# Limiting how many row gathers the GpSimd queue keeps outstanding

A Trainium2 kernel in raw Bass, reviewed for correctness before it was run.

## The reference

~~~python
import numpy as np
import jax
import jax.numpy as jnp
def _softmax(x, axis=-1):
    return jax.nn.softmax(x, axis=axis)
def _gelu(x):
    return jax.nn.gelu(x, approximate=True)
def _silu(x):
    return jax.nn.silu(x)
def _sigmoid(x):
    return jax.nn.sigmoid(x)
def _layernorm(x, axis=-1, eps=1e-05):
    m = jnp.mean(x, axis=axis, keepdims=True)
    v = jnp.var(x, axis=axis, keepdims=True)
    return (x - m) / jnp.sqrt(v + eps)
def _scatter_add(tgt, idx, src, axis=0):
    return tgt.at[idx].add(src)
def _segment_sum(src, seg, n):
    return jax.ops.segment_sum(src, seg, n)
kernel_name = 'mk_dlrm_tower_d1_rec_r8_0105bd'
def setup_inputs(seed: int=0):
    np.random.seed(seed)
    _w = jnp.asarray
    def _rec_inputs():
        import jax
        import jax.numpy as jnp
        _tk = jax.random.key(seed)
        dense_ctx = jax.random.normal(jax.random.fold_in(_tk, 190), (2048, 16), jnp.float32)
        ids = jnp.stack([jax.random.randint(jax.random.fold_in(_tk, 200 + f), (2048,), 0, v, jnp.int32) for f, v in enumerate([1000, 1250, 1000, 12500, 1000, 125000, 12500, 1000, 1000, 12500, 12500, 1000, 125000, 1000, 125000, 1250, 125000, 1250, 1000, 1250, 1000, 125000, 125000, 1000, 12500, 125000, 1000, 12500, 1250, 12500, 1250, 1000, 1000, 1000, 1000, 1250, 1000, 1250, 1000, 1250])], axis=1)
        tbl_0 = 0.05 * jax.random.normal(jax.random.fold_in(_tk, 500 + 0), (1000, 32), jnp.float32)
        tbl_1 = 0.05 * jax.random.normal(jax.random.fold_in(_tk, 500 + 1), (1250, 32), jnp.float32)
        tbl_2 = 0.05 * jax.random.normal(jax.random.fold_in(_tk, 500 + 2), (1000, 32), jnp.float32)
        tbl_3 = 0.05 * jax.random.normal(jax.random.fold_in(_tk, 500 + 3), (12500, 32), jnp.float32)
        tbl_4 = 0.05 * jax.random.normal(jax.random.fold_in(_tk, 500 + 4), (1000, 32), jnp.float32)
        tbl_5 = 0.05 * jax.random.normal(jax.random.fold_in(_tk, 500 + 5), (125000, 32), jnp.float32)
        tbl_6 = 0.05 * jax.random.normal(jax.random.fold_in(_tk, 500 + 6), (12500, 32), jnp.float32)
        tbl_7 = 0.05 * jax.random.normal(jax.random.fold_in(_tk, 500 + 7), (1000, 32), jnp.float32)
        tbl_8 = 0.05 * jax.random.normal(jax.random.fold_in(_tk, 500 + 8), (1000, 32), jnp.float32)
        tbl_9 = 0.05 * jax.random.normal(jax.random.fold_in(_tk, 500 + 9), (12500, 32), jnp.float32)
        tbl_10 = 0.05 * jax.random.normal(jax.random.fold_in(_tk, 500 + 10), (12500, 32), jnp.float32)
        tbl_11 = 0.05 * jax.random.normal(jax.random.fold_in(_tk, 500 + 11), (1000, 32), jnp.float32)
        tbl_12 = 0.05 * jax.random.normal(jax.random.fold_in(_tk, 500 + 12), (125000, 32), jnp.float32)
        tbl_13 = 0.05 * jax.random.normal(jax.random.fold_in(_tk, 500 + 13), (1000, 32), jnp.float32)
        tbl_14 = 0.05 * jax.random.normal(jax.random.fold_in(_tk, 500 + 14), (125000, 32), jnp.float32)
        tbl_15 = 0.05 * jax.random.normal(jax.random.fold_in(_tk, 500 + 15), (1250, 32), jnp.float32)
        tbl_16 = 0.05 * jax.random.normal(jax.random.fold_in(_tk, 500 + 16), (125000, 32), jnp.float32)
        tbl_17 = 0.05 * jax.random.normal(jax.random.fold_in(_tk, 500 + 17), (1250, 32), jnp.float32)
        tbl_18 = 0.05 * jax.random.normal(jax.random.fold_in(_tk, 500 + 18), (1000, 32), jnp.float32)
        tbl_19 = 0.05 * jax.random.normal(jax.random.fold_in(_tk, 500 + 19), (1250, 32), jnp.float32)
        tbl_20 = 0.05 * jax.random.normal(jax.random.fold_in(_tk, 500 + 20), (1000, 32), jnp.float32)
        tbl_21 = 0.05 * jax.random.normal(jax.random.fold_in(_tk, 500 + 21), (125000, 32), jnp.float32)
        tbl_22 = 0.05 * jax.random.normal(jax.random.fold_in(_tk, 500 + 22), (125000, 32), jnp.float32)
        tbl_23 = 0.05 * jax.random.normal(jax.random.fold_in(_tk, 500 + 23), (1000, 32), jnp.float32)
        tbl_24 = 0.05 * jax.random.normal(jax.random.fold_in(_tk, 500 + 24), (12500, 32), jnp.float32)
        tbl_25 = 0.05 * jax.random.normal(jax.random.fold_in(_tk, 500 + 25), (125000, 32), jnp.float32)
        tbl_26 = 0.05 * jax.random.normal(jax.random.fold_in(_tk, 500 + 26), (1000, 32), jnp.float32)
        tbl_27 = 0.05 * jax.random.normal(jax.random.fold_in(_tk, 500 + 27), (12500, 32), jnp.float32)
        tbl_28 = 0.05 * jax.random.normal(jax.random.fold_in(_tk, 500 + 28), (1250, 32), jnp.float32)
        tbl_29 = 0.05 * jax.random.normal(jax.random.fold_in(_tk, 500 + 29), (12500, 32), jnp.float32)
        tbl_30 = 0.05 * jax.random.normal(jax.random.fold_in(_tk, 500 + 30), (1250, 32), jnp.float32)
        tbl_31 = 0.05 * jax.random.normal(jax.random.fold_in(_tk, 500 + 31), (1000, 32), jnp.float32)
        tbl_32 = 0.05 * jax.random.normal(jax.random.fold_in(_tk, 500 + 32), (1000, 32), jnp.float32)
        tbl_33 = 0.05 * jax.random.normal(jax.random.fold_in(_tk, 500 + 33), (1000, 32), jnp.float32)
        tbl_34 = 0.05 * jax.random.normal(jax.random.fold_in(_tk, 500 + 34), (1000, 32), jnp.float32)
        tbl_35 = 0.05 * jax.random.normal(jax.random.fold_in(_tk, 500 + 35), (1250, 32), jnp.float32)
        tbl_36 = 0.05 * jax.random.normal(jax.random.fold_in(_tk, 500 + 36), (1000, 32), jnp.float32)
        tbl_37 = 0.05 * jax.random.normal(jax.random.fold_in(_tk, 500 + 37), (1250, 32), jnp.float32)
        tbl_38 = 0.05 * jax.random.normal(jax.random.fold_in(_tk, 500 + 38), (1000, 32), jnp.float32)
        tbl_39 = 0.05 * jax.random.normal(jax.random.fold_in(_tk, 500 + 39), (1250, 32), jnp.float32)
        _rk = jax.random.fold_in(_tk, 7)
        W_top1 = 0.0354441 * jax.random.normal(jax.random.fold_in(_tk, 801), (796, 512), jnp.float32)
        W_top2 = 0.0441942 * jax.random.normal(jax.random.fold_in(_tk, 802), (512, 256), jnp.float32)
        W_top3 = 0.0625 * jax.random.normal(jax.random.fold_in(_tk, 803), (256, 1), jnp.float32)
        b_top1 = jnp.zeros((512,), jnp.float32)
        b_top2 = jnp.zeros((256,), jnp.float32)
        return (dense_ctx, ids, tbl_0, tbl_1, tbl_2, tbl_3, tbl_4, tbl_5, tbl_6, tbl_7, tbl_8, tbl_9, tbl_10, tbl_11, tbl_12, tbl_13, tbl_14, tbl_15, tbl_16, tbl_17, tbl_18, tbl_19, tbl_20, tbl_21, tbl_22, tbl_23, tbl_24, tbl_25, tbl_26, tbl_27, tbl_28, tbl_29, tbl_30, tbl_31, tbl_32, tbl_33, tbl_34, tbl_35, tbl_36, tbl_37, tbl_38, tbl_39, W_top1, b_top1, W_top2, b_top2, W_top3)
    dense_ctx, ids, tbl_0, tbl_1, tbl_2, tbl_3, tbl_4, tbl_5, tbl_6, tbl_7, tbl_8, tbl_9, tbl_10, tbl_11, tbl_12, tbl_13, tbl_14, tbl_15, tbl_16, tbl_17, tbl_18, tbl_19, tbl_20, tbl_21, tbl_22, tbl_23, tbl_24, tbl_25, tbl_26, tbl_27, tbl_28, tbl_29, tbl_30, tbl_31, tbl_32, tbl_33, tbl_34, tbl_35, tbl_36, tbl_37, tbl_38, tbl_39, W_top1, b_top1, W_top2, b_top2, W_top3 = _rec_inputs()
    def _L0_rec_setup():
        import jax, jax.numpy as jnp
        import numpy as np
        NUM_FIELDS = 40
        _I_IDX, _J_IDX = np.triu_indices(NUM_FIELDS, k=1)
        key = jax.random.key(seed)
        k1, k2 = jax.random.split(key)
        batch, num_fields, embed_dim = (1024, NUM_FIELDS, 32)
        num_interactions = num_fields * (num_fields - 1) // 2
        embeddings = jax.random.normal(k1, (batch, num_fields, embed_dim), dtype=jnp.float32)
        W = jax.random.normal(k2, (num_interactions, embed_dim, embed_dim), dtype=jnp.float32)
        return {'embeddings': embeddings, 'W': W}
    _L0_rec_all = _L0_rec_setup()
    _L0_rec_in = {k: v for k, v in _L0_rec_all.items() if k in ('W',)}
    del _L0_rec_all
    return {'dense_ctx': dense_ctx, 'ids': ids, 'tbl_0': tbl_0, 'tbl_1': tbl_1, 'tbl_2': tbl_2, 'tbl_3': tbl_3, 'tbl_4': tbl_4, 'tbl_5': tbl_5, 'tbl_6': tbl_6, 'tbl_7': tbl_7, 'tbl_8': tbl_8, 'tbl_9': tbl_9, 'tbl_10': tbl_10, 'tbl_11': tbl_11, 'tbl_12': tbl_12, 'tbl_13': tbl_13, 'tbl_14': tbl_14, 'tbl_15': tbl_15, 'tbl_16': tbl_16, 'tbl_17': tbl_17, 'tbl_18': tbl_18, 'tbl_19': tbl_19, 'tbl_20': tbl_20, 'tbl_21': tbl_21, 'tbl_22': tbl_22, 'tbl_23': tbl_23, 'tbl_24': tbl_24, 'tbl_25': tbl_25, 'tbl_26': tbl_26, 'tbl_27': tbl_27, 'tbl_28': tbl_28, 'tbl_29': tbl_29, 'tbl_30': tbl_30, 'tbl_31': tbl_31, 'tbl_32': tbl_32, 'tbl_33': tbl_33, 'tbl_34': tbl_34, 'tbl_35': tbl_35, 'tbl_36': tbl_36, 'tbl_37': tbl_37, 'tbl_38': tbl_38, 'tbl_39': tbl_39, 'W_top1': W_top1, 'b_top1': b_top1, 'W_top2': W_top2, 'b_top2': b_top2, 'W_top3': W_top3, 'L0_rec_W': _L0_rec_in['W']}
def reference(dense_ctx, ids, tbl_0, tbl_1, tbl_2, tbl_3, tbl_4, tbl_5, tbl_6, tbl_7, tbl_8, tbl_9, tbl_10, tbl_11, tbl_12, tbl_13, tbl_14, tbl_15, tbl_16, tbl_17, tbl_18, tbl_19, tbl_20, tbl_21, tbl_22, tbl_23, tbl_24, tbl_25, tbl_26, tbl_27, tbl_28, tbl_29, tbl_30, tbl_31, tbl_32, tbl_33, tbl_34, tbl_35, tbl_36, tbl_37, tbl_38, tbl_39, W_top1, b_top1, W_top2, b_top2, W_top3, L0_rec_W):
    import jax
    import jax.numpy as jnp
    def _L0_rec_ref(embeddings, W):
        import jax, jax.numpy as jnp
        import numpy as np
        NUM_FIELDS = 40
        _I_IDX, _J_IDX = np.triu_indices(NUM_FIELDS, k=1)
        vi = embeddings[:, _I_IDX, :]
        vj = embeddings[:, _J_IDX, :]
        return jnp.einsum('bke,kef,bkf->bk', vi, W, vj)
    e = jnp.stack([tbl_0[ids[:, 0]], tbl_1[ids[:, 1]], tbl_2[ids[:, 2]], tbl_3[ids[:, 3]], tbl_4[ids[:, 4]], tbl_5[ids[:, 5]], tbl_6[ids[:, 6]], tbl_7[ids[:, 7]], tbl_8[ids[:, 8]], tbl_9[ids[:, 9]], tbl_10[ids[:, 10]], tbl_11[ids[:, 11]], tbl_12[ids[:, 12]], tbl_13[ids[:, 13]], tbl_14[ids[:, 14]], tbl_15[ids[:, 15]], tbl_16[ids[:, 16]], tbl_17[ids[:, 17]], tbl_18[ids[:, 18]], tbl_19[ids[:, 19]], tbl_20[ids[:, 20]], tbl_21[ids[:, 21]], tbl_22[ids[:, 22]], tbl_23[ids[:, 23]], tbl_24[ids[:, 24]], tbl_25[ids[:, 25]], tbl_26[ids[:, 26]], tbl_27[ids[:, 27]], tbl_28[ids[:, 28]], tbl_29[ids[:, 29]], tbl_30[ids[:, 30]], tbl_31[ids[:, 31]], tbl_32[ids[:, 32]], tbl_33[ids[:, 33]], tbl_34[ids[:, 34]], tbl_35[ids[:, 35]], tbl_36[ids[:, 36]], tbl_37[ids[:, 37]], tbl_38[ids[:, 38]], tbl_39[ids[:, 39]]], axis=1)
    z = _L0_rec_ref(e, L0_rec_W)
    z = z.reshape(z.shape[0], -1)
    h = jnp.concatenate([z, dense_ctx], axis=1)
    h = jnp.maximum(h @ W_top1 + b_top1, 0.0)
    h = jnp.maximum(h @ W_top2 + b_top2, 0.0)
    y = h @ W_top3
    return y
_drawn_inputs = setup_inputs
def setup_inputs(seed=0):
    import zlib
    import numpy as np
    out = dict(_drawn_inputs(seed))
    spreads = {'b_top1': (0.0, 0.1), 'b_top2': (0.0, 0.1)}
    factors = {}
    for name, (base, spread) in spreads.items():
        noise = np.random.default_rng([zlib.crc32(name.encode()), seed]).standard_normal(out[name].shape)
        drawn = base * np.exp(spread * noise) if base else spread * noise
        out[name] = jnp.asarray(drawn.astype(out[name].dtype))
    for name, factor in factors.items():
        out[name] = (out[name] * factor).astype(out[name].dtype)
    return out
~~~

## The kernel before

This version passed the check below.

~~~python
import math
from contextlib import ExitStack
import numpy as np
import concourse.bass as bass
from concourse import mybir
F32 = mybir.dt.float32
BF16 = mybir.dt.bfloat16
I32 = mybir.dt.int32
I16 = mybir.dt.int16
ACT = mybir.ActivationFunctionType
ALU = mybir.AluOpType
PART = 128
BATCH, FIELDS, EMB, DENSE = 2048, 40, 32, 16
HID1, HID2 = 512, 256
CHUNK = 512
CHUNKS = BATCH // CHUNK
Q = PART // EMB
GROUPS = FIELDS // Q
GATHERS = CHUNK // EMB
PAIRS = FIELDS * (FIELDS - 1) // 2
PER_KT = EMB // Q
DENSE_ROW = Q * (PER_KT - 1)
M1, M2 = HID1 // PART, HID2 // PART
MIXES = ((0, 1, 1, 1), (0, 0, 0, 1), (1, 1, 0, 0))
def plan_quads():
    quads = []
    for p in range(GROUPS // 2):
        c, g = 2 * p, 2 * p + 1
        mix = [("mix", p, k) for k in range(len(MIXES))]
        both = [[(0, g, ("group", c)), (1, g, mix[2]), (2, c, mix[1]), (3, c, mix[1])],
                [(0, c, ("group", g)), (1, c, mix[0]), (3, g, ("group", g)), (2, g, mix[2])]]
        of_c = [[(r, c, ("group", other)) for r in range(Q)] for other in range(c)]
        of_g = [[(r, g, ("group", other)) for r in range(Q)] for other in range(c)]
        quads += of_c + of_g[:2] + both + of_g[2:]
    return quads
def fields_of(tile):
    if tile[0] == "group":
        return [tile[1] * Q + q for q in range(Q)]
    return [(2 * tile[1] + side) * Q + q for q, side in enumerate(MIXES[tile[2]])]
def groups_in(tile):
    return {field // Q for field in fields_of(tile)}
QUAD = plan_quads()
QUADS = len(QUAD)
TOTAL = CHUNKS * QUADS
KT = -(-QUADS // PER_KT)
assert QUADS % PER_KT < PER_KT and {frozenset((g * Q + r, f)) for quad in QUAD for r, g, tile in quad for f in fields_of(tile)
                                    if f != g * Q + r} == {frozenset((a, b)) for b in range(FIELDS) for a in range(b)}
def groups_of(n):
    return {g for g in range(GROUPS) for _, moving, tile in QUAD[n] if g == moving or g in groups_in(tile)}
def mixed_of(n):
    return next((tile[1] for _, _, tile in QUAD[n] if tile[0] == "mix"), None)
def first_quad(g):
    return next(n for n in range(QUADS) if g in groups_of(n))
def last_quad(g):
    return [n for n in range(QUADS) if g in groups_of(n)][-1]
MIXED = [[n for n in range(QUADS) if mixed_of(n) == p] for p in range(GROUPS // 2)]
ROW_SLOTS, ET_SLOTS, PROD_SLOTS, IDS_SLOTS = 4, 14, 3, 3
PAIR_BANKS = 3
TRANSPOSE_AHEAD = 1
LOADS = [(0, 3), (3, 10), (10, 21), (21, 36), (36, QUADS)]
LAYERS = [(KT, M1), (M1, M2), (M2, 1)]
MLP_OUTS = M1 + M2 + 1
MLP_STEPS = [(layer_, m_, k_) for layer_, (ins_, outs_) in enumerate(LAYERS)
             for m_ in range(outs_) for k_ in range(ins_)]
def mlp_out(layer, m):
    return sum(outs for _, outs in LAYERS[:layer]) + m
HOT_ROWS = 1000
HOT_FIELDS = [0, 2, 4, 7, 8, 11, 13, 18, 20, 23, 26, 31, 32, 33, 34, 36]
PERM = HOT_FIELDS + [f for f in range(FIELDS) if f not in HOT_FIELDS]
HOT_GROUPS = len(HOT_FIELDS) // Q
HOT_COUNT = (4, 4, 4, 4)
HOTS = [(t, g) for t in range(CHUNKS) for g in range(HOT_COUNT[t])]
GATHERED = [(t, g) for t in range(CHUNKS) for g in range(HOT_COUNT[t], GROUPS)]
UNITS, PARTS_OF = 8, 3
HOT_SLOTS = 4
SPLITS = [(g, part) for g in range(HOT_GROUPS) for part in range(PARTS_OF - 1)]
def batches(t, steps):
    tiles = {}
    for step in steps:
        tiles.setdefault(step[1:4], []).append(step)
    made = []
    for at, tile in enumerate(tiles.values()):
        if t == CHUNKS - 1:
            starts = list(range(0, len(tile) - (at == 0), 2))
        else:
            starts = list(range(0, len(tile) - 1, 2)) if HOT_COUNT[t + 1] < HOT_GROUPS else [0, 4] if at < 2 else [0]
        made += [tile[a:b] for a, b in zip(starts, starts[1:] + [len(tile)])]
    return made
CYCLES = [(0,)] + [(at, at + 1) for at in range(1, TOTAL - 1, 2)] + [(TOTAL - 1,)]
def plan_sides():
    sides = {at: [] for at in range(TOTAL)}
    for h, at in ((2, 0), (3, 2)):
        for u in range(UNITS):
            sides[at + u // HOT_SLOTS].append(("hot", h, u))
    own = HOT_COUNT[0]
    units = [("hot", h, u) for h in range(own, own + HOT_COUNT[1]) for u in range(UNITS)]
    for k, unit in enumerate(units):
        sides[UNITS_FROM + k // 3 * 4 + k % 3].append(unit)
    for t in range(1, CHUNKS):
        steps = batches(t, [("mlp", t - 1) + step for step in MLP_STEPS])
        hots = [h for h, (t_, _) in enumerate(HOTS) if t_ == t + 1]
        twos = range(t * QUADS + 1, (t + 1) * QUADS, 2)
        blocks = []
        for batch in steps:
            blocks.append(batch)
            if batch[-1][2] == 0 and batch[-1][3] < len(hots) and batch[-1][4] == KT - 1:
                blocks += [(hots[batch[-1][3]], u) for u in range(0, UNITS, 2)]
        assert len(blocks) <= len(twos)
        for at, block in zip(twos, blocks):
            if isinstance(block, tuple):
                h, u = block
                sides[at].append(("hot", h, u))
                sides[at + 1].append(("hot", h, u + 1))
            else:
                sides[at] += block
    for k, n in enumerate(EARLY_AT):
        sides[(CHUNKS - 1) * QUADS + n].append(("mlp", CHUNKS - 1, 0, 0, k))
    return sides
UNITS_FROM = 7
EARLY_AT = (41, 41, 43, 45, 47)
SIDES = plan_sides()
def plan_look_ups():
    parts = {at: [] for at in range(TOTAL)}
    spread = 0
    for at, items in SIDES.items():
        for kind, *step in items:
            if kind == "hot":
                for part in range(PARTS_OF):
                    if HOTS[step[0]][0] == 1:
                        parts[UNITS_FROM + spread // 9 * 4 + max(0, spread % 9 - 1) // 2].append((*step, part))
                        spread += 1
                    else:
                        parts[at].append((*step, part))
    return parts
LOOK_UPS = plan_look_ups()
EARLY = [("mlp", CHUNKS - 1, 0, 0, k) for k in range(len(EARLY_AT))]
def by_scalar(h, u):
    t, g = HOTS[h]
    return [g > 1 and u == 5, ((h - HOT_COUNT[0]) * UNITS + u) % 3 > 0, u % 2 == 1][min(t, 2)]
def made_until(h, u, scalar):
    return sum(by_scalar(h_, u_) == scalar for h_ in range(len(HOTS)) for u_ in range(UNITS) if (h_, u_) <= (h, u))
MADE_AHEAD = 4
MAKES = {at: [] for at in range(TOTAL)}
MAKES[0] = [(2, u) for u in range(HOT_SLOTS, UNITS)]
for unit in range(UNITS):
    MAKES[3 if by_scalar(3, unit) else 1 + unit // HOT_SLOTS].append((3, unit))
for side_at, items in SIDES.items():
    for item in items:
        if item[0] == "hot" and HOTS[item[1]][0] > 1:
            MAKES[side_at - MADE_AHEAD].append(item[1:])
        elif item[0] == "hot" and HOTS[item[1]][0] == 1:
            MAKES[side_at - (2 if by_scalar(*item[1:]) else 4)].append(item[1:])
def steps_of(at):
    return [item for item in SIDES[at] if item[0] == "mlp"]
def use_of(item):
    return ("hot", item[1]) if item[0] == "hot" else ("mlp", item[1], mlp_out(item[2], item[3]))
USES = list(dict.fromkeys([("hot", 0), ("hot", 1)] + [use_of(item) for at in SIDES for item in SIDES[at]]))
USE_BEFORE = dict(zip(USES[1:], USES))
LAST_MADE = {unit[0]: at for at, made in MAKES.items() for unit in made}
IDS_AT = {}
for later in range(IDS_SLOTS + 2, len(HOTS)):
    IDS_AT.setdefault(LAST_MADE[later - IDS_SLOTS] + 2, []).append(later)
MIXED_AT = {t * QUADS + first_quad(2 * p + 1) - (2 if p == 0 else 0): (t, p) for t in range(CHUNKS) for p in range(GROUPS // 2)
            if (t, p) != (0, 0)}
FIRST_MIXES = [(0, 0, 0, 1), (0, 1, 0, 3), (0, 2, 2, 4), (1, 0, 1, 2), (1, 0, 2, 4), (1, 1, 3, 4), (1, 2, 0, 2)]
assert all({q for side_, k_, a, b in FIRST_MIXES if (side_, k_) == (side, k) for q in range(a, b)} ==
           {q for q in range(Q) if MIXES[k][q] == side} for side in range(2) for k in range(len(MIXES)))
PARTS_AT = list(range(GATHERS))
TWO_WORK, STEP_WORK, UNIT_WORK, PRODUCT_WORK = 4.25, 0.86, 0.62, 1.15
FIRST_AHEAD, LAST_AHEAD = 23, 6
def plan_work():
    now, halves, begins = 0, [], []
    for cycle in CYCLES:
        items = [item[0] for at in cycle for item in SIDES[at]]
        end = now + TWO_WORK * len(cycle) / 2 + STEP_WORK * items.count("mlp") + UNIT_WORK * items.count("hot")
        end = max(end, now + 2 * len(cycle) * PRODUCT_WORK)
        begins += [now, end - 3 * PRODUCT_WORK][:len(cycle)]
        halves += [now + 1.5 * PRODUCT_WORK, now + 2.5 * PRODUCT_WORK, end - PRODUCT_WORK, end][:2 * len(cycle)]
        now = end
    return halves, begins
def plan_gathers():
    _, begins = plan_work()
    needed = [begins[t * QUADS + first_quad(g) - TRANSPOSE_AHEAD] - LAST_AHEAD for t, g in GATHERED]
    due, now = [], -FIRST_AHEAD
    while len(due) < GATHERS * len(GATHERED):
        pace, k = min(((needed[k] - now) / (GATHERS * (k + 1) - len(due)), k) for k in range(len(due) // GATHERS, len(GATHERED)))
        due += [now + pace * i for i in range(GATHERS * (k + 1) - len(due))]
        now = needed[k]
    return due
HALVES_DONE, GATHERS_DUE = plan_work()[0], plan_gathers()
def halves_due(k, m):
    return sum(done <= GATHERS_DUE[k * GATHERS + m] for done in HALVES_DONE)
def units_due(k, m):
    return math.floor(2 * UNITS * (1 + GATHERS_DUE[k * GATHERS + m] / (FIRST_AHEAD - 5)))
def wait(engine, semaphore, count):
    if count > 0:
        engine.wait_ge(semaphore, count)
def hots_until(t, g):
    return HOTS.index((t, g)) + 1
def gathered_until(t, g):
    return sum(h <= (t, g) for h in GATHERED)
def build(nc, ids, bases, table, hot_ids, hot_table, dense, wt, w1, b1, w2, b2, w3, out):
    ctx = ExitStack()
    with ctx:
        def sb(name, shape, dt=F32):
            return ctx.enter_context(nc.sbuf_tensor(name, shape, dt))
        def sem(name):
            return ctx.enter_context(nc.semaphore(name))
        weights = sb("weights", [PART, QUADS, PART])
        rows = sb("rows", [PART, ROW_SLOTS, CHUNK])
        eT = sb("eT", [PART, ET_SLOTS + len(MIXES), CHUNK])
        prods = sb("prods", [PART, PROD_SLOTS, Q, CHUNK])
        zs = sb("zs", [PART, 2, KT, CHUNK])
        h1s = sb("h1s", [PART, M1, CHUNK])
        h2s = sb("h2s", [PART, M2, CHUNK])
        y_s = sb("y_s", [PART, CHUNK // Q])
        w1s = sb("w1s", [PART, KT, HID1])
        w2s = sb("w2s", [PART, M1, HID2])
        w3s = sb("w3s", [PART, M2])
        b1s = sb("b1s", [PART, M1])
        b2s = sb("b2s", [PART, M2])
        idx = sb("idx", [PART, GROUPS, CHUNKS, GATHERS], I32)
        base = sb("base", [PART, GROUPS], I32)
        dense_s = sb("dense_s", [DENSE, CHUNK])
        ids16 = sb("ids16", [PART, IDS_SLOTS, Q, CHUNK], I16)
        code = sb("code", [PART, UNITS], I32)
        minus_code = sb("minus_code", [PART, UNITS])
        ones = sb("ones", [PART, 1])
        hot = sb("hot", [PART, HOT_SLOTS, Q, CHUNK], BF16)
        parts = sb("parts", [PART, HOT_GROUPS, PARTS_OF, Q * UNITS * EMB], BF16)
        select = sb("select", [PART, EMB + DENSE_ROW])
        place = sb("place", [DENSE, Q, EMB])
        tps = ctx.enter_context(nc.psum_tensor("tps", [PART, PAIR_BANKS, 2, CHUNK], F32))
        zps = ctx.enter_context(nc.psum_tensor("zps", [PART, CHUNK], F32))
        mlp_ps = ctx.enter_context(nc.psum_tensor("mlp_ps", [PART, CHUNK], F32))
        spare = zs[:, :, :, :].rearrange("p a k c -> p (a k c)")
        group_cols = Q * UNITS * EMB
        raw_parts = [spare[:, g * group_cols:(g + 1) * group_cols] for g in range(HOT_GROUPS)]
        part_of = [[parts[:, g, part, :] for part in range(PARTS_OF)] for g in range(HOT_GROUPS)]
        between_banks = [mlp_ps[:, :]] * MLP_OUTS
        last_banks = [mlp_ps[:, :]] + [tps[:, at // 2, at % 2, :] for at in range(MLP_OUTS - 1)]
        ids_loaded = sem("ids_loaded")
        ids_based = sem("ids_based")
        rows_gathered = [sem(f"rows_gathered{s}") for s in range(ROW_SLOTS)]
        w_loaded = [sem(f"w_loaded{s}") for s in range(len(LOADS))]
        hot_ids_loaded = [sem(f"hot_ids_loaded{s}") for s in range(IDS_SLOTS)]
        hot_table_loaded = [sem(f"hot_table_loaded{g}") for g in range(HOT_GROUPS)]
        rounded = sem("rounded")
        remainder = sem("remainder")
        hot_made_dve = sem("hot_made_dve")
        hot_made_act = sem("hot_made_act")
        codes_turned = sem("codes_turned")
        distances = sem("distances")
        hot_used = sem("hot_used")
        hot_drained = sem("hot_drained")
        code_built = sem("code_built")
        consts_built = sem("consts_built")
        place_built = sem("place_built")
        mlp_loaded = sem("mlp_loaded")
        dense_loaded = sem("dense_loaded")
        transposed = sem("transposed")
        mixed = sem("mixed")
        mixed_first = sem("mixed_first")
        t_filled = sem("t_filled")
        multiplied = sem("multiplied")
        reduced = sem("reduced")
        z_drained = sem("z_drained")
        mlp_filled = sem("mlp_filled")
        mlp_drained = sem("mlp_drained")
        y_stored = sem("y_stored")
        gather_order = list(dict.fromkeys(g for _, g in GATHERED))
        def based_at(g):
            return gather_order.index(g) + 1
        def slot_free(engine, k):
            if k >= ET_SLOTS:
                t, g = divmod(k - ET_SLOTS, GROUPS)
                engine.wait_ge(multiplied, 2 * (t * QUADS + last_quad(g) + 1))
        def slot_of(t, g):
            return (t * GROUPS + g) % ET_SLOTS
        def group_there(engine, t, g):
            if g < HOT_COUNT[t]:
                engine.wait_ge(hot_drained, hots_until(t, g))
            else:
                engine.wait_ge(transposed, gathered_until(t, g))
        def groups_there(engine, t, n):
            for g in sorted(groups_of(n)):
                if first_quad(g) == n:
                    group_there(engine, t, g)
        block = ctx.enter_context(nc.Block())
        @block.sync
        def _(sp):
            def load_ids(h):
                t, g = HOTS[h]
                if h >= IDS_SLOTS:
                    wait(sp, hot_made_dve, made_until(h - IDS_SLOTS, UNITS - 1, False))
                    wait(sp, hot_made_act, made_until(h - IDS_SLOTS, UNITS - 1, True))
                sp.dma_start(ids16[:, h % IDS_SLOTS].rearrange("p q c -> p (q c)"),
                             hot_ids[0, g, t].partition_broadcast(PART)).then_inc(hot_ids_loaded[h % IDS_SLOTS], 16)
            def load_dense(t):
                wait(sp, reduced, (t - 1) * QUADS + PER_KT * (KT - 1) + 1)
                sp.dma_start(dense_s[:, :], dense[:, t * CHUNK:(t + 1) * CHUNK]).then_inc(dense_loaded, 16)
            def load_weights(a, b):
                for (from_, to), loaded in list(zip(LOADS, w_loaded))[a:b]:
                    sp.dma_start(weights[:, from_:to, :], wt[:, from_:to, :]).then_inc(loaded, 16)
            def mix(t, p):
                for g in (2 * p, 2 * p + 1):
                    group_there(sp, t, g)
                t_, p_ = divmod(t * len(MIXED) + p - 1, len(MIXED))
                wait(sp, multiplied, 2 * (t_ * QUADS + MIXED[p_][-1] + 1))
                for k, sides in enumerate(MIXES):
                    for side in range(2):
                        part = slice(EMB * sides.index(side), EMB * (sides.index(side) + sides.count(side)))
                        sp.dma_start(eT[part, ET_SLOTS + k, :],
                                     eT[part, slot_of(t, 2 * p + side), :]).then_inc(mixed, 16)
            def load_table(g):
                sp.dma_start(raw_parts[g], hot_table[:, g]).then_inc(hot_table_loaded[g], 16)
            sp.dma_start(idx[:], ids).then_inc(ids_loaded, 16)
            sp.dma_start(base[:], bases).then_inc(ids_loaded, 16)
            load_table(0)
            load_ids(0)
            load_table(1)
            load_ids(1)
            load_weights(0, 1)
            load_table(2)
            load_ids(2)
            load_table(3)
            load_weights(1, 2)
            load_ids(3)
            load_weights(2, len(LOADS))
            load_ids(4)
            for dst, src in ((w1s, w1), (w2s, w2), (w3s, w3), (b1s, b1), (b2s, b2)):
                sp.dma_start(dst[:], src).then_inc(mlp_loaded, 16)
            load_dense(0)
            for at in range(TOTAL):
                for h in IDS_AT.get(at, []):
                    load_ids(h)
                if at in MIXED_AT:
                    mix(*MIXED_AT[at])
                if at > 0 and at % QUADS == 0:
                    load_dense(at // QUADS)
        @block.gpsimd
        def _(pool):
            pool.iota(code[:, :], pattern=[[1, UNITS]], base=0, channel_multiplier=UNITS).then_inc(code_built, 1)
            pool.memset(place[:, :, :], 0.0).then_inc(place_built, 1)
            pool.wait_ge(place_built, 1)
            pool.affine_select(out=place[:, :, DENSE_ROW:], in_=place[:, :, DENSE_ROW:], compare_op=ALU.not_equal,
                               fill=1.0, base=0, pattern=[[-Q, Q], [-1, Q]],
                               channel_multiplier=1).then_inc(place_built, 1)
            for k, (t, g) in enumerate(GATHERED):
                wait(pool, ids_based, based_at(g))
                wait(pool, transposed, k - ROW_SLOTS + 1)
                for m in range(GATHERS):
                    if m in PARTS_AT:
                        if GATHERS_DUE[k * GATHERS + m] < 0:
                            wait(pool, hot_used, units_due(k, m))
                        else:
                            wait(pool, multiplied, halves_due(k, m))
                    pool.indirect_dma_start(
                        rows[:, k % ROW_SLOTS, m * EMB:(m + 1) * EMB], None, table,
                        bass.IndirectOffsetOnAxis(ap=idx[:, g, t, m:m + 1], axis=0),
                    ).then_inc(rows_gathered[k % ROW_SLOTS], 16)
        @block.scalar
        def _(act):
            def split_at(g, part):
                return SPLITS.index((g, part)) + 1
            def drain_z(t, kt):
                if t == 0 and kt == 0:
                    act.wait_ge(remainder, len(SPLITS))
                act.wait_ge(reduced, t * QUADS + min((kt + 1) * PER_KT, QUADS))
                act.activation(zs[:, t % 2, kt, :], zps[:, :], ACT.Copy).then_inc(z_drained, 1)
            def drain_mlp(t, banks, layer, m):
                out_tile = mlp_out(layer, m)
                act.wait_ge(mlp_filled, t * MLP_OUTS + out_tile + 1)
                if layer < 2:
                    dst, bias = [(h1s, b1s), (h2s, b2s)][layer]
                    act.activation(dst[:, m, :], banks[out_tile], ACT.Relu,
                                   bias=bias[:, m:m + 1]).then_inc(mlp_drained, 1)
                else:
                    wait(act, y_stored, t * 16)
                    act.activation(y_s[:, :], banks[out_tile][:, 0:CHUNK // Q],
                                   ACT.Copy).then_inc(mlp_drained, 1)
                    act.wait_ge(mlp_drained, t * MLP_OUTS + MLP_OUTS)
                    act.dma_start(out[0:1, t * CHUNK:(t + 1) * CHUNK].rearrange("o (q b) -> (o q) b", q=Q),
                                  y_s[0:PART:EMB, :]).then_inc(y_stored, 16)
            def round_part(g, part):
                if part == 0:
                    act.wait_ge(hot_table_loaded[g], 16)
                else:
                    act.wait_ge(remainder, split_at(g, part - 1))
                act.activation(part_of[g][part], raw_parts[g], ACT.Copy).then_inc(rounded, 1)
            def make_unit(h, u):
                if u == [by_scalar(h, u_) for u_ in range(UNITS)].index(True):
                    act.wait_ge(hot_ids_loaded[h % IDS_SLOTS], 16 * (h // IDS_SLOTS + 1))
                act.wait_ge(hot_used, h * UNITS + u - HOT_SLOTS + 1)
                columns = hot[:, (h * UNITS + u) % HOT_SLOTS].rearrange("p q c -> p (q c)")
                act.activation(columns, ids16[:, h % IDS_SLOTS].rearrange("p q c -> p (q c)"), ACT.Abs,
                               bias=minus_code[:, u:u + 1]).then_inc(distances, 1)
                act.wait_ge(distances, made_until(h, u, True))
                act.activation(columns, columns, ACT.Relu, scale=-1.0, bias=ones[:, 0:1]).then_inc(hot_made_act, 1)
            def mix_first(side):
                act.wait_ge(hot_drained, side + 1)
                for side_, k, a, b in FIRST_MIXES:
                    if side_ == side:
                        part = slice(EMB * a, EMB * b)
                        act.activation(eT[part, ET_SLOTS + k, :], eT[part, slot_of(0, side), :],
                                       ACT.Copy).then_inc(mixed_first, 1)
            def drain_hot(h):
                t, g = HOTS[h]
                act.wait_ge(hot_used, (h + 1) * UNITS)
                slot_free(act, t * GROUPS + g)
                act.activation(eT[:, slot_of(t, g), :], mlp_ps[:, :], ACT.Copy).then_inc(hot_drained, 1)
            def drain_sums(at):
                if at >= 0 and (at % QUADS == QUADS - 1 or at % QUADS % PER_KT == PER_KT - 1):
                    drain_z(at // QUADS, at % QUADS // PER_KT)
            def drain_tiles(steps):
                for _, t, layer, m, k in steps:
                    if k == LAYERS[layer][0] - 1:
                        drain_mlp(t, between_banks, layer, m)
            round_part(0, 0)
            round_part(0, 1)
            act.wait_ge(code_built, 1)
            act.activation(minus_code[:, :], code[:, :], ACT.Copy, scale=-1.0).then_inc(codes_turned, 1)
            round_part(1, 0)
            round_part(1, 1)
            round_part(2, 0)
            drain_hot(0)
            mix_first(0)
            drain_hot(1)
            round_part(2, 1)
            mix_first(1)
            round_part(3, 0)
            act.wait_ge(codes_turned, 1)
            act.wait_ge(consts_built, 2 + Q)
            make_unit(2, 5)
            round_part(3, 1)
            for cycle in CYCLES:
                at = cycle[0]
                if at == QUADS + 1:
                    act.wait_ge(mlp_loaded, 16 * 5)
                units = [unit for quad in cycle for unit in MAKES[quad] if by_scalar(*unit) and unit != (2, 5)]
                for unit in units:
                    if HOTS[unit[0]][0] < 2:
                        make_unit(*unit)
                drain_tiles(steps_of(at))
                drain_sums(at - 1)
                if len(cycle) == 2:
                    drain_sums(at)
                for kind, *step in [item for quad in cycle for item in SIDES[quad]]:
                    if kind == "hot" and step[1] == UNITS - 1:
                        drain_hot(step[0])
                for unit in units:
                    if HOTS[unit[0]][0] > 1:
                        make_unit(*unit)
            drain_z(CHUNKS - 1, KT - 1)
            for layer, (_, outs) in enumerate(LAYERS):
                for m in range(outs):
                    drain_mlp(CHUNKS - 1, last_banks, layer, m)
            act.wait_ge(y_stored, 16 * CHUNKS)
        @block.vector
        def _(dve):
            def rest(g, part):
                dve.wait_ge(rounded, SPLITS.index((g, part)) + 1)
                if part == 1:
                    dve.wait_ge(remainder, SPLITS.index((g, 0)) + 1)
                dst = raw_parts[g] if part == 0 else part_of[g][2]
                dve.tensor_tensor(dst, raw_parts[g], part_of[g][part], ALU.subtract).then_inc(remainder, 1)
            def make_unit(h, u):
                if h == 0 and u == 0:
                    dve.wait_ge(code_built, 1)
                if u == [by_scalar(h, u_) for u_ in range(UNITS)].index(False):
                    dve.wait_ge(hot_ids_loaded[h % IDS_SLOTS], 16 * (h // IDS_SLOTS + 1))
                wait(dve, hot_used, h * UNITS + u - HOT_SLOTS + 1)
                dve.tensor_scalar(hot[:, (h * UNITS + u) % HOT_SLOTS], ids16[:, h % IDS_SLOTS],
                                  code[:, u:u + 1], None, ALU.is_equal).then_inc(hot_made_dve, 1)
            def transpose(k):
                t, g = GATHERED[k]
                dve.wait_ge(rows_gathered[k % ROW_SLOTS], (k // ROW_SLOTS + 1) * (16 * GATHERS))
                slot_free(dve, t * GROUPS + g)
                dve.transpose(eT[:, slot_of(t, g), :], rows[:, k % ROW_SLOTS, :]).then_inc(transposed, 1)
            dve.wait_ge(ids_loaded, 32)
            for g in gather_order:
                group = idx[:, g].rearrange("p t m -> p (t m)")
                dve.tensor_tensor(group, group, base[:, g:g + 1].to_broadcast([PART, CHUNKS * GATHERS]),
                                  ALU.add).then_inc(ids_based, 1)
            dve.memset(select[:, :], 0.0).then_inc(consts_built, 1)
            dve.wait_ge(consts_built, 1)
            for q in range(Q):
                dve.memset(select[EMB * q:EMB * (q + 1), DENSE_ROW + q:DENSE_ROW + q + 1],
                           1.0).then_inc(consts_built, 1)
            dve.memset(ones[:, :], 1.0).then_inc(consts_built, 1)
            rest(0, 0)
            for u in range(2):
                make_unit(0, u)
            rest(0, 1)
            for u in range(2, UNITS):
                make_unit(0, u)
                if u == 4:
                    rest(1, 0)
            rest(1, 1)
            for u in range(UNITS):
                make_unit(1, u)
            rest(2, 0)
            for u in range(HOT_SLOTS):
                make_unit(2, u)
            rest(2, 1)
            done = 0
            for at in range(TOTAL):
                t, n = divmod(at, QUADS)
                ahead = min(at + TRANSPOSE_AHEAD, TOTAL - 1)
                ahead = (ahead // QUADS, max(max(groups_of(n)) for n in range(ahead % QUADS + 1)))
                while done < len(GATHERED) and GATHERED[done] <= ahead:
                    transpose(done)
                    done += 1
                groups_there(dve, t, n)
                if mixed_of(n) is not None:
                    if at < 2:
                        dve.wait_ge(mixed_first, len(FIRST_MIXES))
                    else:
                        dve.wait_ge(mixed, 16 * 2 * len(MIXES) * (t * len(MIXED) + mixed_of(n)))
                for half in range(2):
                    a, b = [slot_of(t, tile[1]) if tile[0] == "group" else ET_SLOTS + tile[2]
                            for _, _, tile in QUAD[n][2 * half:2 * half + 2]]
                    tiles = eT[:, a, :].unsqueeze(1).to_broadcast([PART, 2, CHUNK]) if a == b else eT[:, a:b + 1:b - a, :]
                    dve.wait_ge(t_filled, 2 * at + half + 1)
                    dve.tensor_tensor(prods[:, at % PROD_SLOTS, 2 * half:2 * half + 2, :],
                                      tps[:, (2 * at + half) % PAIR_BANKS, :, :], tiles, ALU.mult).then_inc(multiplied, 1)
                if at == 0:
                    rest(3, 0)
                for unit in MAKES[at]:
                    if not by_scalar(*unit):
                        make_unit(*unit)
                if at == 0:
                    rest(3, 1)
        @block.tensor
        def _(pe):
            def transform(at):
                t, n = divmod(at, QUADS)
                if t == 0 and n in [a for a, _ in LOADS]:
                    pe.wait_ge(w_loaded[[a for a, _ in LOADS].index(n)], 16)
                groups_there(pe, t, n)
                for half in range(2):
                    wait(pe, multiplied, 2 * at + half - PAIR_BANKS + 1)
                    for bank, (r, g, _) in enumerate(QUAD[n][2 * half:2 * half + 2]):
                        part = slice(EMB * r, EMB * (r + 1))
                        last = pe.matmul(tps[:, (2 * at + half) % PAIR_BANKS, bank, :], weights[part, n, :],
                                         eT[part, slot_of(t, g), :], start=True, stop=True)
                    last.then_inc(t_filled, 1)
            def add_dense(t):
                pe.wait_ge(dense_loaded, 16 * (t + 1))
                if t == 0:
                    pe.wait_ge(place_built, 2)
                for r in range(Q):
                    pe.matmul(zps[EMB * r:EMB * (r + 1), :], place[:, r, :],
                              dense_s[:, :], start=True, stop=False)
            def reduce(at):
                t, n = divmod(at, QUADS)
                kt, slot = divmod(n, PER_KT)
                if slot == 0:
                    wait(pe, z_drained, t * KT + kt)
                    if kt == KT - 1:
                        add_dense(t)
                pe.wait_ge(multiplied, 2 * at + 2)
                off = DENSE_ROW - Q * slot
                for bank, (r, _, _) in enumerate(QUAD[n]):
                    last = pe.matmul(zps[EMB * r:EMB * (r + 1), :], select[:, off:off + EMB],
                                     prods[:, at % PROD_SLOTS, bank, :],
                                     start=kt < KT - 1 and slot == 0, stop=slot == PER_KT - 1 or n == QUADS - 1)
                last.then_inc(reduced, 1)
            def bank_free(use):
                kind, *before = USE_BEFORE[use]
                if kind == "hot":
                    pe.wait_ge(hot_drained, before[0] + 1)
                else:
                    pe.wait_ge(mlp_drained, before[0] * MLP_OUTS + before[1] + 1)
            def look_up(h, u, part):
                t, g = HOTS[h]
                at = h * UNITS + u
                if part == 0:
                    if u == 0 and h > 0:
                        bank_free(("hot", h))
                    if by_scalar(h, u):
                        pe.wait_ge(hot_made_act, made_until(h, u, True))
                    else:
                        pe.wait_ge(hot_made_dve, made_until(h, u, False))
                if t == 0 and u == 0:
                    if part < 2:
                        pe.wait_ge(rounded, SPLITS.index((g, part)) + 1)
                    else:
                        pe.wait_ge(remainder, SPLITS.index((g, 1)) + 1)
                for q in range(Q):
                    col = (q * UNITS + u) * EMB
                    last = pe.matmul(mlp_ps[EMB * q:EMB * (q + 1), :], part_of[g][part][:, col:col + EMB],
                                     hot[:, at % HOT_SLOTS, q, :], start=u == 0 and part == 0,
                                     stop=u == UNITS - 1 and part == PARTS_OF - 1)
                if part == PARTS_OF - 1:
                    last.then_inc(hot_used, 1)
            def look_ups(at):
                for step in LOOK_UPS[at]:
                    look_up(*step)
            def mlp(t, banks, layer, m, k):
                out_tile = mlp_out(layer, m)
                if k == 0 and banks is between_banks:
                    bank_free(("mlp", t, out_tile))
                if m == 0 and layer > 0:
                    pe.wait_ge(mlp_drained, t * MLP_OUTS + mlp_out(layer - 1, k) + 1)
                if layer == 0 and m == 0:
                    pe.wait_ge(z_drained, t * KT + k + 1)
                end = k == LAYERS[layer][0] - 1
                if layer < 2:
                    last = pe.matmul(banks[out_tile], [w1s, w2s][layer][:, k, m * PART:(m + 1) * PART],
                                     [zs[:, t % 2, k, :], h1s[:, k % M1, :]][layer], start=k == 0, stop=end)
                else:
                    for q in range(Q):
                        last = pe.matmul(banks[out_tile][EMB * q:EMB * q + 1, 0:CHUNK // Q], w3s[:, k:k + 1],
                                         h2s[:, k, q * CHUNK // Q:(q + 1) * CHUNK // Q], start=k == 0, stop=end)
                if end:
                    last.then_inc(mlp_filled, 1)
            for h in range(2):
                for u in range(UNITS):
                    for part in range(PARTS_OF):
                        look_up(h, u, part)
            pe.wait_ge(consts_built, 1 + Q)
            for cycle in CYCLES:
                at = cycle[0]
                steps = steps_of(at)
                if at == QUADS + 1:
                    pe.wait_ge(mlp_loaded, 16 * 5)
                together = len(steps) > 0
                transform(at)
                if not together and at > 0:
                    reduce(at - 1)
                for _, t, layer, m, k in steps:
                    mlp(t, between_banks, layer, m, k)
                look_ups(at)
                if len(cycle) == 2:
                    transform(at + 1)
                if together:
                    reduce(at - 1)
                if len(cycle) == 2:
                    reduce(at)
                    look_ups(at + 1)
            reduce(TOTAL - 1)
            wait(pe, mlp_drained, (CHUNKS - 1) * MLP_OUTS)
            for layer, (ins, outs) in enumerate(LAYERS):
                for k in range(ins):
                    for m in range(outs):
                        if ("mlp", CHUNKS - 1, layer, m, k) not in EARLY:
                            mlp(CHUNKS - 1, last_banks, layer, m, k)
def kernel(**inputs):
    import concourse.bacc as bacc
    from concourse.bass_utils import run_bass_kernel_spmd
    x = {name: np.asarray(a) for name, a in inputs.items()}
    ids = x["ids"][:, PERM].reshape(CHUNKS, GATHERS, EMB, GROUPS, Q).transpose(4, 2, 3, 0, 1)
    ids = ids.reshape(PART, GROUPS, CHUNKS, GATHERS)
    tables = [x[f"tbl_{f}"] for f in range(FIELDS)]
    first = np.cumsum([0] + [len(a) for a in tables[:-1]], dtype=np.int32)
    bases = np.repeat(first[PERM].reshape(GROUPS, Q).T, EMB, axis=0)
    hot_ids = np.ascontiguousarray(x["ids"][:, HOT_FIELDS]).view(np.int16)
    hot_ids = hot_ids.reshape(CHUNKS, CHUNK, HOT_GROUPS, Q, 2).transpose(4, 2, 0, 3, 1)
    hot_table = np.zeros((HOT_GROUPS, Q, PART * UNITS, EMB), tables[0].dtype)
    for at, f in enumerate(HOT_FIELDS):
        hot_table[at // Q, at % Q, :HOT_ROWS] = tables[f]
    hot_table = hot_table.reshape(HOT_GROUPS, Q, PART, UNITS * EMB).transpose(2, 0, 1, 3)
    number = {}
    for a in range(FIELDS):
        for b in range(a + 1, FIELDS):
            number[a, b] = len(number)
    w = x["L0_rec_W"]
    wt = np.zeros((Q, EMB, QUADS, Q, EMB), w.dtype)
    w1 = np.zeros((KT, PART, HID1), x["W_top1"].dtype)
    met = set()
    for n in range(QUADS):
        for r, g, tile in QUAD[n]:
            for q, place in enumerate(fields_of(tile)):
                a, b = PERM[place], PERM[g * Q + r]
                if a == b or number[min(a, b), max(a, b)] in met:
                    continue
                met.add(number[min(a, b), max(a, b)])
                k = number[min(a, b), max(a, b)]
                wt[r, :, n, q, :] = w[k].T if a < b else w[k]
                w1[n // PER_KT, EMB * r + Q * (n % PER_KT) + q] = x["W_top1"][k]
    for d in range(DENSE):
        w1[KT - 1, EMB * (d // Q) + DENSE_ROW + d % Q] = x["W_top1"][PAIRS + d]
    arrays = {
        "ids": ids,
        "bases": bases,
        "table": np.concatenate(tables),
        "hot_ids": hot_ids.reshape(2, HOT_GROUPS, CHUNKS, Q * CHUNK),
        "hot_table": hot_table.reshape(PART, HOT_GROUPS, Q * UNITS * EMB),
        "dense": x["dense_ctx"].T,
        "wt": wt.reshape(PART, QUADS, PART),
        "w1": w1.transpose(1, 0, 2),
        "b1": x["b_top1"].reshape(M1, PART).T,
        "w2": x["W_top2"].reshape(M1, PART, HID2).transpose(1, 0, 2),
        "b2": x["b_top2"].reshape(M2, PART).T,
        "w3": x["W_top3"].reshape(M2, PART).T,
    }
    arrays = {f"in_{name}": np.ascontiguousarray(a) for name, a in arrays.items()}
    nc = bacc.Bacc("TRN2", target_bir_lowering=False, num_devices=1)
    aps = {name: nc.dram_tensor(name, a.shape, mybir.dt.from_np(a.dtype), kind="ExternalInput").ap()
           for name, a in arrays.items()}
    out = nc.dram_tensor("out_y", (BATCH, 1), F32, kind="ExternalOutput").ap()
    build(nc, aps["in_ids"], aps["in_bases"], aps["in_table"], aps["in_hot_ids"],
          aps["in_hot_table"], aps["in_dense"], aps["in_wt"],
          aps["in_w1"], aps["in_b1"], aps["in_w2"], aps["in_b2"], aps["in_w3"], out.rearrange("b o -> o b"))
    r = run_bass_kernel_spmd(nc, [arrays], core_ids=[0])
    return r.results[0]["out_y"]
~~~

## The change

The change paces the embedding gathers more tightly, so that the GpSimd queue does not flood the DMA engines that also carry the weight loads, the id loads and the small `eT` copies. Before it issues a gather, the Pool engine waits for the gather `IN_FLIGHT` places earlier in the sequence to land, so about two are outstanding at any time. The helper `landed` turns that earlier gather's running number into its row slot's semaphore and the count expected there. The existing pacing by `hot_used` and `multiplied` stays as it was.

~~~diff
--- before.py
+++ after.py
@@ -165,8 +165,9 @@
 FIRST_MIXES = [(0, 0, 0, 1), (0, 1, 0, 3), (0, 2, 2, 4), (1, 0, 1, 2), (1, 0, 2, 4), (1, 1, 3, 4), (1, 2, 0, 2)]
 assert all({q for side_, k_, a, b in FIRST_MIXES if (side_, k_) == (side, k) for q in range(a, b)} ==
            {q for q in range(Q) if MIXES[k][q] == side} for side in range(2) for k in range(len(MIXES)))
 PARTS_AT = list(range(GATHERS))
+IN_FLIGHT = 2
 TWO_WORK, STEP_WORK, UNIT_WORK, PRODUCT_WORK = 4.25, 0.86, 0.62, 1.15
 FIRST_AHEAD, LAST_AHEAD = 23, 6
 def plan_work():
     now, halves, begins = 0, [], []
@@ -189,8 +190,11 @@
     return due
 HALVES_DONE, GATHERS_DUE = plan_work()[0], plan_gathers()
 def halves_due(k, m):
     return sum(done <= GATHERS_DUE[k * GATHERS + m] for done in HALVES_DONE)
+def landed(k, m):
+    i = k * GATHERS + m - IN_FLIGHT
+    return i // GATHERS % ROW_SLOTS, 16 * (i // GATHERS // ROW_SLOTS * GATHERS + i % GATHERS + 1)
 def units_due(k, m):
     return math.floor(2 * UNITS * (1 + GATHERS_DUE[k * GATHERS + m] / (FIRST_AHEAD - 5)))
 def wait(engine, semaphore, count):
     if count > 0:
@@ -350,8 +354,11 @@
                 wait(pool, ids_based, based_at(g))
                 wait(pool, transposed, k - ROW_SLOTS + 1)
                 for m in range(GATHERS):
                     if m in PARTS_AT:
+                        if k * GATHERS + m >= IN_FLIGHT:
+                            slot, count = landed(k, m)
+                            pool.wait_ge(rows_gathered[slot], count)
                         if GATHERS_DUE[k * GATHERS + m] < 0:
                             wait(pool, hot_used, units_due(k, m))
                         else:
                             wait(pool, multiplied, halves_due(k, m))
~~~

## The check

The check is the build for the chip, then a run in the instruction-level simulator with its race detector on. The run must end, and the outputs must be finite and agree with the reference within bounds. The ways it can end:

A. it passes
B. a data race: two accesses to the same memory (SBUF, PSUM or DRAM) that nothing orders, a PSUM bank conflict among them
C. a semaphore race: a wait that different increments can meet, or an increment or clear that is not ordered with a wait and can change what the wait sees
D. deadlock or hang: instructions wait on each other for ever, whether the build finds the cycle, the simulator stops, or the run times out
E. NaN or inf turns up in an output or on the way
F. wrong values: finite, but they differ from the reference by more than the check allows
G. a read of memory that was never written or still holds another tile's data, or an access out of bounds
H. the build refuses the kernel: no space, an operand or instruction that the hardware rules do not allow, or a check of the builder such as low-precision accumulation
I. the chip stops the program with an error

## The review, before the run

The change adds waits on the Pool engine only. No buffer, shape, operand or arithmetic step changes, so the risk lies in the new waits: whether they can be met, and what meeting them proves.

**Count arithmetic.** `GATHERS` is 512/32 = 16. `GATHERED` has 4 chunks × 6 groups = 24 entries, so there are 384 gathers. `landed` computes `i = k * GATHERS + m - IN_FLIGHT`. The slot is `i // GATHERS % ROW_SLOTS`, and the count is 16 × (16 × earlier uses of the slot + index in the group + 1). For k=0, m=2 this gives slot 0, count 16. For k=1, m=0 it gives slot 0, count 240. For k=4, m=2 it gives slot 0, count 272. The guard `k * GATHERS + m >= IN_FLIGHT` keeps `i` non-negative. The numbers match the increments nominally due by then.

**Deadlock.** Each wait names gathers that Pool has already issued, and those need no later instruction in order to land. `wait(pool, transposed, k - ROW_SLOTS + 1)` and the `hot_used` and `multiplied` waits are unchanged. No new cycle is visible.

**Data in `rows`.** The transpose waits for `(k // ROW_SLOTS + 1) * (16 * GATHERS)`, the whole total of every gather issued into that slot so far. The next group in that slot is held by `transposed`. That wait remains unambiguous, and extra waits cannot weaken it. `idx` is still covered by `ids_based`.

**What the new waits prove.** This is the place that deserves the least trust: `pool.wait_ge(rows_gathered[slot], count)`. All 16 gathers of a group increment the same semaphore, `rows_gathered[k % ROW_SLOTS]`, by 16 each.

At k=0, m=2 Pool has issued gathers 0 and 1 and has waited for neither. It then waits for `rows_gathered[0] >= 16`. Gather 0 finishing meets that wait, but so does gather 1 finishing first, or a mixture of both gathers' partial increments.

At m=3 the wait is for 32 with gathers 0, 1 and 2 issued. If 1 and 2 have landed, it passes without gather 0.

The same holds for m=2 to 15 in each group, and for m=0, where gather 15 of the previous group may be pending while 14 is awaited. Only m=1 waits for a full group total (256 × uses). Of the 382 new waits, 23 are of that safe kind and 359 are not.

Sharing one issuing queue does not repair this. The Trainium skill's "DMA: Bandwidth & Descriptors" says that DMAs from one engine are not ordered in completion. It also says that a multiple-of-16 wait on a semaphore shared by DMAs in flight can pass early through a later DMA's increments.

The rest of the kernel avoids the pattern. `w_loaded` and `hot_table_loaded` have one semaphore per load. `hot_ids_loaded` has one per slot, with reuse held back. `ids_loaded`, `mlp_loaded` and `mixed` are awaited only at the total of a whole batch. Before this change `rows_gathered` was too.

No data is consumed on the strength of the new waits, so an early pass would only loosen the pacing. Values and memory ordering stay right. A detector that checks which increments can satisfy a wait should still object at the third gather. The remaining way to pass is that the detector treats DMAs from one Pool queue as completing in order.

**Found safe.** PSUM banks and start/stop flags are untouched. `eT` slot reuse through `slot_free` is untouched. The `mixed` and `mixed_first` counts are untouched. No dtype or capacity changes. The largest `rows_gathered` value is 6 × 256 = 1536, as before. Slower gathers only delay the transposes, which already wait for the full total.

Chances: A 20%, B 3%, C 72%, D 2%, E 0.5%, F 0.5%, G 0.5%, H 1%, I 0.5%.

Forecast: C

## The result

The version failed with a semaphore race.

~~~text
SemaphoreRace: Pool (I-303) waits for semaphore $102 rows_gathered0 >= 16, which can be met by Pool (I-297) (incremented it to 16) and also by Pool (I-300) (incremented it to 32): on hardware the wait may pass after either.
~~~

## The repair

A later version passed the same check. Against the failing version:

~~~diff
--- before.py
+++ after.py
@@ -192,8 +192,8 @@
 def halves_due(k, m):
     return sum(done <= GATHERS_DUE[k * GATHERS + m] for done in HALVES_DONE)
 def landed(k, m):
-    i = k * GATHERS + m - IN_FLIGHT
-    return i // GATHERS % ROW_SLOTS, 16 * (i // GATHERS // ROW_SLOTS * GATHERS + i % GATHERS + 1)
+    i = k * GATHERS + m
+    return i // GATHERS % ROW_SLOTS, i % IN_FLIGHT, 16 * ((i // GATHERS // ROW_SLOTS * GATHERS + i % GATHERS) // IN_FLIGHT + 1)
 def units_due(k, m):
     return math.floor(2 * UNITS * (1 + GATHERS_DUE[k * GATHERS + m] / (FIRST_AHEAD - 5)))
 def wait(engine, semaphore, count):
@@ -245,7 +245,7 @@
         last_banks = [mlp_ps[:, :]] + [tps[:, at // 2, at % 2, :] for at in range(MLP_OUTS - 1)]
         ids_loaded = sem("ids_loaded")
         ids_based = sem("ids_based")
-        rows_gathered = [sem(f"rows_gathered{s}") for s in range(ROW_SLOTS)]
+        rows_gathered = [[sem(f"rows_gathered{s}_{turn}") for turn in range(IN_FLIGHT)] for s in range(ROW_SLOTS)]
         w_loaded = [sem(f"w_loaded{s}") for s in range(len(LOADS))]
         hot_ids_loaded = [sem(f"hot_ids_loaded{s}") for s in range(IDS_SLOTS)]
         hot_table_loaded = [sem(f"hot_table_loaded{g}") for g in range(HOT_GROUPS)]
@@ -356,8 +356,8 @@
                 for m in range(GATHERS):
                     if m in PARTS_AT:
                         if k * GATHERS + m >= IN_FLIGHT:
-                            slot, count = landed(k, m)
-                            pool.wait_ge(rows_gathered[slot], count)
+                            slot, turn, count = landed(k, m - IN_FLIGHT)
+                            pool.wait_ge(rows_gathered[slot][turn], count)
                         if GATHERS_DUE[k * GATHERS + m] < 0:
                             wait(pool, hot_used, units_due(k, m))
                         else:
@@ -365,7 +365,7 @@
                     pool.indirect_dma_start(
                         rows[:, k % ROW_SLOTS, m * EMB:(m + 1) * EMB], None, table,
                         bass.IndirectOffsetOnAxis(ap=idx[:, g, t, m:m + 1], axis=0),
-                    ).then_inc(rows_gathered[k % ROW_SLOTS], 16)
+                    ).then_inc(rows_gathered[k % ROW_SLOTS][m % IN_FLIGHT], 16)
         @block.scalar
         def _(act):
             def split_at(g, part):
@@ -481,7 +481,8 @@
                                   code[:, u:u + 1], None, ALU.is_equal).then_inc(hot_made_dve, 1)
             def transpose(k):
                 t, g = GATHERED[k]
-                dve.wait_ge(rows_gathered[k % ROW_SLOTS], (k // ROW_SLOTS + 1) * (16 * GATHERS))
+                for turn in range(IN_FLIGHT):
+                    dve.wait_ge(rows_gathered[k % ROW_SLOTS][turn], (k // ROW_SLOTS + 1) * (16 * GATHERS // IN_FLIGHT))
                 slot_free(dve, t * GROUPS + g)
                 dve.transpose(eT[:, slot_of(t, g), :], rows[:, k % ROW_SLOTS, :]).then_inc(transposed, 1)
             dve.wait_ge(ids_loaded, 32)
~~~

## Which parts matter

Each of these was run through the same check:

- only the part of the repair at lines 195 to 196 (from `i = k * GATHERS + m - IN_FLIGHT`) of the failing version: was refused by the build ("ValueError: too many values to unpack (expected 2) /   line 710, in kernel: build(nc, aps["in_ids"], aps["in_bases"], aps["in_table"], aps["in_hot_ids"], /   line 345, in build: @block.gpsimd")
- only the part of the repair at lines 359 to 360 (from `slot, count = landed(k, m)`) of the failing version: was refused by the build ("ValueError: not enough values to unpack (expected 3, got 2) /   line 710, in kernel: build(nc, aps["in_ids"], aps["in_bases"], aps["in_table"], aps["in_hot_ids"], /   line 345, in build: @block.gpsimd")
- the repair without its part at lines 195 to 196 (from `i = k * GATHERS + m - IN_FLIGHT`) of the failing version: was refused by the build ("ValueError: not enough values to unpack (expected 3, got 2) /   line 711, in kernel: build(nc, aps["in_ids"], aps["in_bases"], aps["in_table"], aps["in_hot_ids"], /   line 345, in build: @block.gpsimd")
- the repair without its part at lines 359 to 360 (from `slot, count = landed(k, m)`) of the failing version: was refused by the build ("ValueError: too many values to unpack (expected 2) /   line 711, in kernel: build(nc, aps["in_ids"], aps["in_bases"], aps["in_table"], aps["in_hot_ids"], /   line 345, in build: @block.gpsimd")

## Why

**The fault.** `then_inc(rows_gathered[k % ROW_SLOTS], 16)` gives all 16 gathers of a group one semaphore. The change added waits for intermediate values of it: `pool.wait_ge(rows_gathered[slot], count)`. With `IN_FLIGHT = 2`, one further gather on that semaphore has usually been issued by then, and nothing orders the completions of the two.

The message can be counted out. In `landed`, slot 0 with count 16 comes only from `i = 0`, which is k=0, m=2. In code order Pool has by then issued gather 0 and gather 1, both into slot 0. The guard `k * GATHERS + m >= IN_FLIGHT` is false for m=0 and m=1, so Pool has waited for the landing of neither.

Each gather adds 16. The tool counts them as I-297 (to 16) and I-300 (to 32), and I-303 waits for `>= 16`. If gather 1 completes first, its 16 alone satisfies the wait meant for gather 0. Partial increments of both gathers could also add up to 16.

The pattern continues. For m from 2 to 15 the wait asks for one gather less than the group has issued. At m=0 of a later group it asks for the previous group's 15th gather while the 16th may be outstanding. Only m=1 asks for the full total. That makes 359 ambiguous waits of 382; the tool reported only one.

The old use was sound. `transpose` waited for `(k // ROW_SLOTS + 1) * (16 * GATHERS)`, the sum of everything issued on the slot so far, because `wait(pool, transposed, k - ROW_SLOTS + 1)` holds back the slot's next group.

**The repair.** It cures the ambiguity. These lines work together:

- `rows_gathered` becomes one semaphore per slot and turn.
- The gather increments `rows_gathered[k % ROW_SLOTS][m % IN_FLIGHT]`.
- `landed` returns the turn `i % IN_FLIGHT` and 16 times the number of gathers due on that turn's semaphore.
- The Pool wait uses that turn.
- `transpose` waits for both turns, each at half the former total.

At k=0, m=2 the wait is now turn 0 `>= 16`, and only gather 0 has been issued there. At m=4 it is turn 0 `>= 32`, with gathers 0 and 2 issued. At k=1, m=0 it is 128, with eight gathers issued. At k=4, m=2 it is 144, with nine. `GATHERS` is even, so the parity of `i` equals that of `m`.

Each wait therefore asks for everything issued so far on its semaphore, and a gather is issued only after its predecessor on that semaphore has landed. Two gathers may still be outstanding, one on each turn.

Moving the subtraction of `IN_FLIGHT` from `landed` to its call is rearrangement and does not affect the race.

**What the partial runs settle.** All four shown were refused by the build with `ValueError`, because `landed` and its caller disagreed on returning two values or three. They show that helper and caller must change together. None reached the simulator, so none isolates the fault. The semaphore list, the increment and the `transpose` lines were not tested separately in the runs shown; their role rests on the arithmetic and on the whole repair passing.

By the same arithmetic, `IN_FLIGHT = 1` in the failing version would make every wait a full total, at the price of one outstanding gather (not run).

## On a chip

The wait can pass early on a chip too: the Trainium skill's "DMA: Bandwidth & Descriptors" reports that a later DMA's engine completions can fill the count when two DMAs in flight share a semaphore. By the code this would loosen only the pacing, since no data is read on the strength of these waits and `transpose` waits for the slot's full total. No run on a chip is shown.

## The review in hindsight

The review was right. The deciding step was "At k=0, m=2 Pool has issued gathers 0 and 1 and has waited for neither", after which it compared the wait for 16 with every increment already issued on `rows_gathered[0]`. The tool reported that semaphore, that count, and the two increments to 16 and 32.

It had first noted that "The numbers match the increments nominally due by then" and did not stop there. It asked which increments could meet each wait, and found the m=1 waits safe because they ask for the full total. It also kept the pacing question apart from data safety, so it did not mistake the fault for a memory race on `rows`. No real flaw shows.

## What to carry to other kernels

When a change adds a wait on a DMA semaphore that was previously awaited only at a batch total, compare the awaited count with the sum of all increments that can have been issued on that semaphore before the wait passes. If more can have been issued than awaited, and nothing orders the later DMA behind the awaited ones, it can satisfy the wait, even from the same queue. To keep N DMAs outstanding and still wait for each one singly, not only for a batch total, rotate at least N semaphores, wait for the predecessor on a semaphore to land before issuing the next DMA there, and recount every other wait on the old semaphore for each new one.
